# A change to a kernel

A Trainium2 kernel in raw Bass. Each change is traced through the code before it is run; then its result is given, and at the end why.

## The inputs

From the reference program:

~~~python
kernel_name = 'mk_early_fusion_d2_tok_img512_r4_e7622a'
~~~

The reference program's inputs, by name, type and shape:

~~~text
x: float32 [16, 3, 96, 96]
txt: float32 [16, 512, 128]
L0_tok_w: float32 [128, 768]
L0_tok_b: float32 [128]
L0_attn_W1: float32 [128, 640]
L0_attn_b1: float32 [640]
L0_attn_W2: float32 [256, 128]
L0_attn_b2: float32 [128]
L0_attn_gamma: float32 [2, 128]
L0_attn_beta: float32 [2, 128]
L0_attn_norm_scale: float32 []
L0_ffn_W_router: float32 [128, 32]
L0_ffn_b_router: float32 [32]
L0_ffn_W_up: float32 [8, 128, 341]
L0_ffn_b_up: float32 [8, 341]
L0_ffn_W_down: float32 [32, 341, 128]
L0_ffn_b_down: float32 [32, 128]
L1_attn_Wqkv: float32 [384, 128]
L1_attn_gamma: float32 [384]
L1_attn_beta: float32 [384]
L1_attn_Wproj: float32 [128, 128]
L1_attn_bproj: float32 [128]
L1_ffn_ln_scale: float32 [128]
L1_ffn_ln_bias: float32 [128]
L1_ffn_shared_in_w: float32 [512, 128]
L1_ffn_shared_out_w: float32 [128, 256]
L1_ffn_shared_out_b: float32 [128]
L1_ffn_expert_in_w: float32 [512, 128]
L1_ffn_expert_out_weight: float32 [8, 128, 256]
L1_ffn_expert_out_bias: float32 [8, 128]
L1_ffn_group_gate_w: float32 [2, 128]
L1_ffn_expert_gate_w: float32 [8, 128]
L1_ffn_group_bias: float32 [2]
L1_ffn_expert_bias: float32 [8]
~~~

## The kernel

This version passes the check below. Parts that the changes do not touch are left out, as marked.

~~~python
import concourse.bass as bass
from concourse import mybir
from contextlib import ExitStack
import numpy as np
F32 = mybir.dt.float32
BF16 = mybir.dt.bfloat16
I32 = mybir.dt.int32
F32R = mybir.dt.float32r
ALU = mybir.AluOpType
ACT = mybir.ActivationFunctionType
AX = mybir.AxisListType
B = 16
P = 128
TEXT = 512
PATCHES = 36
S = TEXT + PATCHES
NT = B * S
HALF = S // 2
# ... lines 19 to 22 left out
NGRP = 4
SEG = NT // NGRP
SEGP = -(-SEG // 32) * 32
TOPK = NT // NE
BLK = 8
CUTS = 2
# ... lines 29 to 43 left out
TILES = -(-NT // CH) * CT
CHUNKS = TILES // CT
NTP = TILES * P
# ... lines 47 to 51 left out
    at = 0
# ... lines 53 to 60 left out
LN_TOTALS = {"centred": lambda n: 8 * NGRP, "evacuated": lambda n: 8 * NGRP, "squared": lambda n: 2 * NGRP,
             "var": lambda n: NGRP, "std": lambda n: NGRP * n, "rstd": lambda n: 3 * NGRP * n,
             "bc": lambda n: 4 * NGRP * n, "scaled": lambda n: 4 * NGRP * n, "joined": lambda n: 4 * NGRP * (n - 1), "eps": lambda n: n}
# ... lines 64 to 67 left out
def layernorm(nc, k, H, XN, variants, tag, gain=None):
    sets = NGRP
    with ExitStack() as st:
        sb = lambda n, s, d: st.enter_context(nc.sbuf_tensor(f"{tag}_{n}", s, d))
        ps = lambda n, s: st.enter_context(nc.psum_tensor(f"{tag}_{n}", s, F32))
        nv = len(variants)
        sq = [sb(f"square{g}", [P, S], F32) for g in range(NGRP)]
        rstd = [sb(f"rstd{v}", [P, HALF], F32) for v in range(nv)]
        rstd_parts = [[[sb(f"rstd{v}{part}{i}", [P, HALF], F32R) for part in range(2)] for v in range(nv)] for i in range(2)]
        eps = [sb(f"eps{v}", [P, 1], F32) for v in range(nv)]
        xc_ps = [ps(f"centred{j}", [P, 512]) for j in range(3)]
        var_ps = ps("var", [P, 512])
        bc_ps = [ps(f"bcast{j}", [P, 2, 512]) for j in range(2)]
        centred, evacuated, squared, var_done, std_done, rstd_done, bc_done, scaled, joined, eps_set = (
            k["ln_sems"][n][0] for n in LN_TOTALS)
        (centred0, evacuated0, squared0, var0, std0, rstd0, bc0, scaled0, joined0, eps0) = (k["ln_sems"][n][1] for n in LN_TOTALS)
        for n, total in LN_TOTALS.items():
            k["ln_sems"][n][1] += total(nv)
        for_h = [sb(f"for_h{g}", [P, S], F32) for g in range(NGRP)] if nv == 2 else None
        block = st.enter_context(nc.Block())
        def tokens(t, i, g, j):
            at = (g * NGRP + i) * S + j * HALF
            return t[:, at:at + HALF]
        def whole(t, i, g):
            at = (g * NGRP + i) * S
            return t[:, at:at + S]
        @block.tensor
        def _(pe):
            def center(i, n):
                c = 8 * i + n
                if c >= 3:
                    pe.wait_ge(evacuated, evacuated0 + c - 2)
                nc.tensor.matmul(xc_ps[c % 3][:, 0:HALF], k["center"][:], tokens(H, i, n // 2, n % 2),
                                 start=True, stop=True).then_inc(centred, 1)
# ... lines 102 to 110 left out
                        last = nc.tensor.matmul(var_ps[32 * g:32 * g + 32, 0:HALF], k["mean_rows"][:, j, :],
                                                sq[g][:, j * HALF:(j + 1) * HALF], start=j == 0, stop=j == 1)
# ... lines 113 to 122 left out
                        last = nc.tensor.matmul(bc_ps[m % 2][:, j, 0:HALF], k["pick_wide"][:, g, j, :],
                                                rstd_parts[i % 2][v][part][:], start=part == 0, stop=part == 1)
# ... lines 125 to 155 left out
            def square(i, g):
                pool.wait_ge(evacuated, evacuated0 + 8 * i + 2 * g + 2)
                if i > 0:
                    pool.wait_ge(var_done, var0 + i)
                nc.gpsimd.tensor_tensor(sq[g][:], whole(XN, i, g), whole(XN, i, g), ALU.mult).then_inc(squared, 1)
# ... lines 161 to 214 left out
        sem = lambda n: nc.alloc_semaphore(f"in_{n}")
# ... lines 216 to 221 left out
        img_in, text_in, const_in, embedded, evacuated, bias_in, cut, laid = (
            sem(n) for n in ("image", "text", "const", "embedded", "evacuated", "bias", "cut", "laid"))
        half = B * PATCHES // 2
        Hb = H[:, 0:NT].rearrange("p (b s) -> p b s", b=B)
        block = st.enter_context(nc.Block())
# ... lines 227 to 248 left out
        def _(act):
            for name, src in consts:
                act.dma_start(k[name][:], x[src]).then_inc(const_in, 16)
            act.wait_ge(const_in, 16 * len(consts))
            at, _ = COLS["tok_b"]
            for j in range(2):
                act.wait_ge(embedded, j + 1)
                nc.scalar.activation(Hb[:, 8 * j:8 * j + 8, 0:PATCHES],
                                     emb[j][:, 0:half].rearrange("p (b s) -> p b s", b=8),
                                     ACT.Identity, bias=k["cols"][:, at:at + 1]).then_inc(evacuated, 1)
        @block.tensor
        def _(pe):
            pe.wait_ge(img_in, 32)
            for j in range(2):
                for t in range(TOK_K):
                    last = nc.tensor.matmul(emb[j][:, 0:half], tok_w[:, t, :], patches[:, t, j * half:(j + 1) * half],
                                            start=t == 0, stop=t == TOK_K - 1)
                last.then_inc(embedded, 1)
# ... lines 267 to 281 left out
                nc.vector.tensor_scalar(k["pick_wide"][:, g], k["pick_row"][:], 0.0, None, ALU.mult).then_inc(cut, 1)
            dve.wait_ge(cut, 6 + NGRP)
            for g in range(NGRP):
                nc.vector.tensor_copy(k["pick_wide"][32 * g:32 * g + 32, g], k["pick_row"][32 * g:32 * g + 32])
    nc.clear_and_free_semaphores([img_in, text_in, const_in, embedded, evacuated, bias_in, cut, laid])
def gated_attention(nc, k, x, H, HN, moe_d):
    used = []
    with ExitStack() as st:
        sb = lambda n, s, d=F32: st.enter_context(nc.sbuf_tensor(f"ga_{n}", s, d))
        ps = lambda n, s: st.enter_context(nc.psum_tensor(f"ga_{n}", s, F32))
        sem = lambda n: used.append(nc.alloc_semaphore(f"ga_{n}")) or used[-1]
        cos = sb("cos", [P, 3, S])
        sin = sb("sin", [P, 3, 2, S])
        GAP = 32
# ... lines 296 to 321 left out
        met, hs_low, qk_low, w_cut = sem("met"), sem("hs_low"), sem("qk_low"), sem("w_cut")
# ... lines 323 to 340 left out
        block = st.enter_context(nc.Block())
# ... lines 342 to 666 left out
        sb = lambda n, s, d=F32: st.enter_context(nc.sbuf_tensor(n, s, d))
# ... lines 668 to 684 left out
def router_norm(nc, k, H, XN, T, PR, keys, desc, half_expert):
    sets = NGRP
    NB32 = SEGP // 32
    first_block = [i * S // 32 for i in range(sets)] + [NB32]
    with ExitStack() as st:
        sb = lambda n, s, d=F32: st.enter_context(nc.sbuf_tensor(f"ln2_{n}", s, d))
        ps = lambda n, s: st.enter_context(nc.psum_tensor(f"ln2_{n}", s, F32))
# ... lines 692 to 695 left out
        sq = [sb(f"square{g}", [P, S]) for g in range(NGRP)]
        rstd = sb("rstd", [P, HALF])
        rstd_parts = [[sb(f"rstd{part}{i}", [P, HALF], F32R) for part in range(2)] for i in range(2)]
        eps = sb("eps", [P, 1])
        xc_ps = [ps(f"centred{j}", [P, 512]) for j in range(2)]
        var_ps = ps("var", [P, 512])
        bc_ps = [ps(f"bcast{j}", [P, 2, 512]) for j in range(2)]
# ... lines 703 to 705 left out
        block = st.enter_context(nc.Block())
        def tokens(t, i, g, j):
            at = (g * NGRP + i) * S + j * HALF
            return t[:, at:at + HALF]
        def whole(t, i, g):
            at = (g * NGRP + i) * S
            return t[:, at:at + S]
# ... lines 713 to 722 left out
        def _(pe):
            def center(i, n):
                c = 8 * i + n
                if c >= 2:
                    pe.wait_ge(evacuated, c - 1)
                nc.tensor.matmul(xc_ps[c % 2][:, 0:HALF], k["center"][:], tokens(H, i, n // 2, n % 2),
                                 start=True, stop=True).then_inc(centred, 1)
            def variance(i):
# ... lines 731 to 738 left out
                        last = nc.tensor.matmul(var_ps[32 * g:32 * g + 32, 0:HALF], k["mean_rows"][:, j, :],
                                                sq[g][:, j * HALF:(j + 1) * HALF], start=j == 0, stop=j == 1)
                last.then_inc(var_done, 1)
            def broadcast(i, g):
                m = 4 * i + g
                if g == 0:
                    pe.wait_ge(rstd_done, 3 * i + 3)
                if m >= 2:
                    pe.wait_ge(scaled, m - 1)
                for j in range(2):
                    for half in range(2):
                        last = nc.tensor.matmul(bc_ps[m % 2][:, j, 0:HALF], k["pick_wide"][:, g, j, :],
                                                rstd_parts[i % 2][half][:], start=half == 0, stop=half == 1)
                last.then_inc(bc_done, 1)
# ... lines 753 to 825 left out
        def _(pool):
            def square(i, g):
                pool.wait_ge(evacuated, 8 * i + 2 * g + 2)
                if i > 0:
                    pool.wait_ge(var_done, i)
                nc.gpsimd.tensor_tensor(sq[g][:], whole(XN, i, g), whole(XN, i, g), ALU.mult).then_inc(squared, 1)
# ... lines 832 to 850 left out
        def _(dve):
# ... lines 852 to 856 left out
            def invert(i):
                dve.wait_ge(std_done, i + 1)
                nc.vector.reciprocal(rstd[:], rstd[:]).then_inc(rstd_done, 1)
                dve.wait_ge(rstd_done, 3 * i + 1)
                part_high, part_low = rstd_parts[i % 2]
                nc.vector.tensor_copy(part_high[:], rstd[:]).then_inc(rstd_done, 1)
                dve.wait_ge(rstd_done, 3 * i + 2)
                nc.vector.tensor_tensor(part_low[:], rstd[:], part_high[:], ALU.subtract).then_inc(rstd_done, 1)
            def scale(i):
                for g in range(NGRP):
                    m = 4 * i + g
                    dve.wait_ge(bc_done, m + 1)
                    if g % 2 == 0:
                        dve.wait_ge(squared, 2 * i + g // 2 + 1)
                    nc.vector.tensor_tensor(
                        whole(XN, i, g).rearrange("p (a b) -> p a b", a=2),
                        whole(XN, i, g).rearrange("p (a b) -> p a b", a=2),
                        bc_ps[m % 2][:, :, 0:HALF], ALU.mult).then_inc(scaled, 1)
# ... lines 875 to 879 left out
            def total(i):
                dve.wait_ge(exps, i + 1)
                link(nc.vector.tensor_reduce(at(sm, i), blocks(i), AX.X, ALU.add))
                link(nc.vector.reciprocal(at(rs, i), at(sm, i)))
                dve.sem_inc(summed, 1)
# ... lines 885 to 916 left out
def choose_tokens(nc, k, x, XN, T, PR, keys, desc, half_expert, rows_d, slots_d, gather_idx, scatter_idx, used):
    with ExitStack() as st:
        sb = lambda n, s, d=F32: st.enter_context(nc.sbuf_tensor(f"ct_{n}", s, d))
        ps = lambda n, s: st.enter_context(nc.psum_tensor(f"ct_ps_{n}", s, F32))
        sem = lambda n: used.append(nc.alloc_semaphore(f"ct_s_{n}")) or used[-1]
# ... lines 922 to 944 left out
        high = sb("high", [P, CUTS, BLK])
# ... lines 946 to 968 left out
        SCALE = 2.0 ** 40
# ... lines 970 to 978 left out
        block = st.enter_context(nc.Block())
# ... lines 980 to 1113 left out
        def _(act):
# ... lines 1115 to 1120 left out
            for c in range(CUTS):
                last = nc.scalar.activation(above[:, c * WIDE:(c + 1) * WIDE], PR[:, c * WIDE:(c + 1) * WIDE], ACT.Sign, bias=neg_thr[:],
                                            scale=SCALE, accum_out=balance[:, c:c + 1])
# ... lines 1124 to 1132 left out
        def _(pe):
            def total(i, counted, summed):
                pe.wait_ge(counted, i + 1)
                nc.tensor.matmul(tot[:, 0:1], k["same_expert"][:], cnt[:], start=True, stop=True).then_inc(summed, 1)
# ... lines 1137 to 1166 left out
        def _(sp):
            whole = SEG // 32
# ... lines 1169 to 1199 left out
def run_experts(nc, k, x, gather_idx, scatter_idx, rows_d, y_d):
    with ExitStack() as st:
        sb = lambda n, s, d=F32: st.enter_context(nc.sbuf_tensor(f"ex_{n}", s, d))
        ps = lambda n, s: st.enter_context(nc.psum_tensor(f"ex_ps_{n}", s, F32))
        sem = lambda n: st.enter_context(nc.semaphore(f"ex_s_{n}"))
# ... lines 1205 to 1223 left out
        turned, xt_out, up_done, hid_done, down_done, tile_done, y_out, y_free, padded, shared = (
            sem(n) for n in ("turned", "xt_out", "up_done", "hid_done", "down_done", "tile_done", "y_out", "y_free", "padded", "shared"))
        sums = y_d.rearrange("c r d -> (c r) d")
        block = st.enter_context(nc.Block())
# ... lines 1228 to 1241 left out
        def _(pool):
            of = {t: e for e in range(NE) for t in fresh[e]}
            confirmed = [0]
            def gather(t):
                nc.gpsimd.indirect_dma_start(out=rows[t % NR][:], out_offset=None, in_=rows_d,
                                             in_offset=bass.IndirectOffsetOnAxis(ap=gather_idx[:, t:t + 1], axis=0)).then_inc(landed[of[t] % RING], 16)
            def confirm(until):
# ... lines 1249 to 1251 left out
                if n > 0:
                    pool.sem_inc(y_free, n)
# ... lines 1254 to 1269 left out
        def _(pe):
# ... lines 1271 to 1286 left out
            def project_down(e):
# ... lines 1288 to 1302 left out
                else:
                    pe.wait_ge(tile_done, last_tile[e] + 1)
                    pe.sem_inc(down_done, 1)
# ... lines 1306 to 1313 left out
        def _(act):
            at, _ = COLS["up_b"]
            act.wait_ge(padded, 1)
            for e in range(NE):
                act.wait_ge(turned, e + 1)
                n = len(fresh[e]) * P
                nc.scalar.activation(xt[:, fresh[e][0] * P:fresh[e][0] * P + n], xt_ps[e % 2][:, 0:n], ACT.Copy).then_inc(xt_out, 1)
                if e >= 2:
                    act.wait_ge(down_done, e - 1)
                for f, (_, m) in enumerate(FT):
                    act.wait_ge(up_done, 3 * e + f + 1)
                    bias = k["cols"][0:m, at + e // 4 * 3 + f:at + e // 4 * 3 + f + 1]
                    nc.scalar.activation(hid[e % 2][0:m, f, P:P + TOPK], up_ps[0:m, f, 0:TOPK], ACT.Silu, bias=bias).then_inc(hid_done, 1)
# ... lines 1327 to 1350 left out
def add_rows(nc, k, H, y_d):
    with ExitStack() as st:
        sem = lambda n: st.enter_context(nc.semaphore(f"ar_{n}"))
        NBUF = 4
        rows = [[st.enter_context(nc.sbuf_tensor(f"ar_rows{p}{q}", [P, 5, P], F32)) for q in range(2)] for p in range(NBUF)]
        out_ps = [st.enter_context(nc.psum_tensor(f"ar_ps{p}", [P, 2, 512], F32)) for p in range(NBUF)]
        turned, summed, joined = sem("turned"), sem("summed"), sem("joined")
        loaded = [sem(f"loaded{p}") for p in range(NBUF)]
        tail = S - 4 * P
        block = st.enter_context(nc.Block())
        @block.sync
        def _(sp):
            sp.sem_inc(turned, NBUF)
            with sp.Fori(0, B // NBUF) as i:
                for p in range(NBUF):
                    c = NBUF * i + p
                    sp.wait_ge(turned, c + 1)
                    for q in range(2):
                        at = c * S
                        sp.dma_start(rows[p][q][:, 0:4, :], y_d[q][bass.ds(at, 4 * P), :].rearrange("(t p) d -> p t d", p=P)).then_inc(loaded[p], 16)
                        sp.dma_start(rows[p][q][0:tail, 4, :], y_d[q][bass.ds(at + 4 * P, tail), :]).then_inc(loaded[p], 16)
        @block.gpsimd
        def _(pool):
            with pool.Fori(0, B // NBUF) as i:
                for p in range(NBUF):
                    pool.wait_ge(loaded[p], 64 * i + 64)
                    for n, t in ((P, slice(0, 4)), (tail, slice(4, 5))):
                        last = nc.gpsimd.tensor_tensor(rows[p][0][0:n, t], rows[p][0][0:n, t], rows[p][1][0:n, t], ALU.add)
                    last.then_inc(joined, 1)
        @block.tensor
        def _(pe):
            pe.sem_inc(summed, NBUF)
            with pe.Fori(0, B // NBUF) as i:
                for p in range(NBUF):
                    c = NBUF * i + p
                    pe.wait_ge(joined, c + 1)
                    pe.wait_ge(summed, c + 1)
                    for t in range(4):
                        nc.tensor.transpose(out_ps[p][:, 0, t * P:(t + 1) * P], rows[p][0][:, t, :], k["ident"][:])
                    nc.tensor.transpose(out_ps[p][:, 1, 0:tail], rows[p][0][0:tail, 4, :], k["ident"][0:tail, 0:tail]).then_inc(turned, 1)
        @block.vector
        def _(dve):
            with dve.Fori(0, B // NBUF) as i:
                for p in range(NBUF):
                    c = NBUF * i + p
                    dve.wait_ge(turned, NBUF + c + 1)
                    for at, n, bank in ((0, 4 * P, 0), (4 * P, tail, 1)):
                        hb = H[:, bass.ds(c * S + at, n)]
                        last = nc.vector.tensor_tensor(hb, hb, out_ps[p][:, bank, 0:n], ALU.add)
# ... lines 1400 to 1405 stand in the diff
        QKV = sb("qkv", [P, 3, NT])
# ... lines 1407 to 1450 stand in the diff
            act.sem_inc(kept, NQ)
            with act.Fori(0, B // NQ) as i:
# ... lines 1453 to 1459 stand in the diff
            act.wait_ge(stats_done, 1)
# ... lines 1461 to 1521 stand in the diff
        sem = lambda n: st.enter_context(nc.semaphore(f"at_s_{n}"))
        QA = 256
        QR = S - 2 * QA
        KT = 5
        STEPS = 2 * KT
        TAIL = S - 4 * P
        AGAIN = 64
        TWICE = AGAIN + TAIL
        LAST = STEPS - 1
        qs = sb("qs", [P, S], BF16)
        vs = sb("vs", [P, 4 * P + TWICE], BF16)
        vsum = [sb(f"vsum{m}", [P, 1]) for m in range(3)]
        ks = [sb(f"ks{m}", [P, S], BF16) for m in range(3)]
        qm = [sb(f"qm{m}", [P, HEADS, S], BF16) for m in range(3)]
        vv = [sb(f"vv{m}", [P, KT, 2 * P], BF16) for m in range(3)]
        spare = k["down_b3"][:, 0:8 * QA].rearrange("p (h g n) -> p h g n", h=2, g=2)
# ... lines 1538 to 1543 left out
        w3 = sb("w3", [P, 3, P], BF16)
# ... lines 1545 to 1548 left out
        slot = [st.enter_context(nc.psum_tensor(f"at_slot{n}", [P, 2, 512], F32)) for n in range(3)]
        out_ps = [st.enter_context(nc.psum_tensor(f"at_out{j}", [P, 512], F32)) for j in range(2)]
        (w_in, cut, q_rect, k_rect, v_rect, q_lift, k_lift, v_lift, q_spiked, q_ready, k_ready, v_ready, sum_ready, s_ps, by_dve, by_act,
         o_done, vt_ps, v_pos, v_neg, out_relu, out_lift, out_spiked, proj_ps, resid, ready, met, met_act, met_pe) = (sem(n) for n in (
            "w_in", "cut", "q_rect", "k_rect", "v_rect", "q_lift", "k_lift", "v_lift", "q_spiked", "q_ready", "k_ready", "v_ready", "sum_ready",
            "scores", "by_dve", "by_act", "o_done", "vt", "v_pos", "v_neg", "out_relu", "out_lift", "out_spiked", "proj", "resid", "ready",
            "met", "met_act", "met_pe"))
# ... lines 1556 to 1559 left out
        block = st.enter_context(nc.Block())
        def raw(c, b):
            return QKV[:, c, bass.ds(b * S, S)]
# ... lines 1563 to 1582 left out
        def _(sp):
            sp.dma_start(w, x["wproj"]).then_inc(w_in, 16)
            sp.dma_start(headmask[:], x["headmask"]).then_inc(w_in, 16)
        @block.tensor
        def _(pe):
            def score(b, m, T, half, first=False):
# ... lines 1589 to 1598 left out
                pe.sem_inc(met_pe, 1)
# ... lines 1600 to 1609 left out
            def weigh(b, m, T):
# ... lines 1611 to 1619 left out
                pe.sem_inc(met_pe, 1)
# ... lines 1621 to 1670 left out
        def _(act):
            def clip_high(b, m, T, first=False):
# ... lines 1673 to 1677 left out
                act.sem_inc(met_act, 1)
                if T < LAST:
                    r = TWICE if T == 4 else P
                    nc.scalar.activation(to[0:r], of[0:r], ACT.Relu, bias=four[0:r], scale=-1.0).then_inc(by_act, 1)
                else:
                    nc.scalar.activation(to[:, :, 0:2 * QR * KT], of[:, :, 0:2 * QR * KT], ACT.Relu, bias=four[:], scale=-1.0).then_inc(by_act, 1)
# ... lines 1684 to 1689 left out
            def rectify(b, c, done):
                nc.scalar.activation(raw(c, b), raw(c, b), ACT.Relu, bias=up_shift[:, c:c + 1], scale=up_scale[:, c:c + 1]).then_inc(done, 1)
            def out_rectify(b, m, j):
# ... lines 1693 to 1696 left out
                act.sem_inc(met_act, 1)
# ... lines 1698 to 1721 left out
        def lift(eng, dst, of, by):
            return eng.tensor_scalar(dst, of, by, MAGIC, ALU.mult, ALU.add)
# ... lines 1724 to 1819 left out
                nc.vector.scalar_tensor_tensor(hb, out_ps[j][:, 0:width(j)], k["cols"][:, at:at + 1], hb, ALU.add, ALU.add).then_inc(resid, 1)
# ... lines 1821 to 1866 left out
def last_ffn(nc, k, x, H, out):
    with ExitStack() as st:
        sb = lambda n, s, d=F32: st.enter_context(nc.sbuf_tensor(f"ff_{n}", s, d))
        F = sb("tokens", [P, NTP])
# ... lines 1871 to 1873 left out
        high = {n: sb(f"{n}_high", s, F32R) for n, s in shapes.items()}
        low = {n: sb(f"{n}_low", s, F32R) for n, s in shapes.items()}
        last_norm(nc, k, x, H, F, GL, high, low)
        mix_experts(nc, k, H, F, GL, high, low, out)
def last_norm(nc, k, x, H, F, GL, high, low):
    sets = NGRP
    a, eps_value = 1.0 + 1e-5, 1e-10
    groups = [(t, min(16, TILES - t)) for t in range(0, TILES, 16)]
    with ExitStack() as st:
        sb = lambda n, s, d=F32: st.enter_context(nc.sbuf_tensor(f"ln4_{n}", s, d))
        ps = lambda n, s: st.enter_context(nc.psum_tensor(f"ln4_{n}", s, F32))
        sem = lambda n: st.enter_context(nc.semaphore(f"ln4_s_{n}"))
        sq = [sb(f"square{g}", [P, S]) for g in range(NGRP)]
        rstd = sb("rstd", [P, HALF])
        rstd_parts = [[sb(f"rstd{part}{i}", [P, HALF], F32R) for part in range(2)] for i in range(2)]
        eps = sb("eps", [P, 1])
        gates = sb("gates", [P, 32])
        weights = {n: sb(n, list(t.shape)) for n, t in high.items()}
        xc_ps = [ps(f"centred{j}", [P, 512]) for j in range(2)]
        var_ps = ps("var", [P, 512])
        bc_ps = [ps(f"bcast{j}", [P, 2, 512]) for j in range(2)]
        logits_ps = [ps("logits_ps", [P, 512]), var_ps]
        centred, evacuated, squared, var_done, std_done, rstd_done, bc_done, scaled, eps_set = (
            sem(n) for n in ("centred", "evacuated", "squared", "var", "std", "rstd", "bc", "scaled", "eps"))
        gates_in, loaded, affine, gated, turned, split, padded = (sem(n) for n in ("gates_in", "loaded", "affine", "gated", "turned", "split", "padded"))
        block = st.enter_context(nc.Block())
        def tokens(t, i, g, j):
            at = (i * NGRP + g) * S + j * HALF
            return t[:, at:at + HALF]
        def whole(t, i, g):
            at = (i * NGRP + g) * S
            return t[:, at:at + S]
        @block.sync
        def _(sp):
            for name in weights:
                sp.dma_start(weights[name][:], x[name]).then_inc(loaded, 16)
            sp.wait_ge(padded, 1)
            sp.dma_start(gates[:, 0:10], x["gates"]).then_inc(gates_in, 16)
            sp.wait_ge(loaded, 16 * len(weights))
            sp.wait_ge(gates_in, 16)
        @block.tensor
        def _(pe):
            def center(i, n):
                c = 8 * i + n
                if c >= 2:
                    pe.wait_ge(evacuated, c - 1)
                nc.tensor.matmul(xc_ps[c % 2][:, 0:HALF], k["center"][:], tokens(H, i, n // 2, n % 2),
                                 start=True, stop=True).then_inc(centred, 1)
            def variance(i):
# ... lines 1923 to 1930 left out
                        last = nc.tensor.matmul(var_ps[32 * g:32 * g + 32, 0:HALF], k["mean_rows"][:, j, :],
                                                sq[g][:, j * HALF:(j + 1) * HALF], start=j == 0, stop=j == 1)
                last.then_inc(var_done, 1)
            def broadcast(i, g):
                m = 4 * i + g
                if g == 0:
                    pe.wait_ge(rstd_done, 3 * i + 3)
                if m >= 2:
                    pe.wait_ge(scaled, m - 1)
                for j in range(2):
                    for part in range(2):
                        last = nc.tensor.matmul(bc_ps[m % 2][:, j, 0:HALF], k["pick_wide"][:, g, j, :],
                                                rstd_parts[i % 2][part][:], start=part == 0, stop=part == 1)
                last.then_inc(bc_done, 1)
            def gate(n):
                t, count = groups[n]
# ... lines 1947 to 1978 left out
        def _(act):
            def bend(i, g):
                act.wait_ge(scaled, 4 * i + g + 1)
                at, bt = COLS["ln_scale"][0], COLS["ln_bias"][0]
                nc.scalar.activation(whole(F, i, g), whole(F, i, g), ACT.Identity, bias=k["cols"][:, bt:bt + 1],
                                     scale=k["cols"][:, at:at + 1]).then_inc(affine, 1)
# ... lines 1985 to 2006 left out
        def _(pool):
# ... lines 2008 to 2011 left out
            def square(i, g):
                pool.wait_ge(evacuated, 8 * i + 2 * g + 2)
                if i > 0:
                    pool.wait_ge(var_done, i)
                nc.gpsimd.tensor_tensor(sq[g][:], whole(F, i, g), whole(F, i, g), ALU.mult).then_inc(squared, 1)
# ... lines 2017 to 2033 left out
        def _(dve):
            def invert(i):
                dve.wait_ge(std_done, i + 1)
                nc.vector.reciprocal(rstd[:], rstd[:]).then_inc(rstd_done, 1)
                dve.wait_ge(rstd_done, 3 * i + 1)
                part_high, part_low = rstd_parts[i % 2]
                nc.vector.tensor_copy(part_high[:], rstd[:]).then_inc(rstd_done, 1)
                dve.wait_ge(rstd_done, 3 * i + 2)
                nc.vector.tensor_tensor(part_low[:], rstd[:], part_high[:], ALU.subtract).then_inc(rstd_done, 1)
            def scale(i):
                for g in range(NGRP):
                    m = 4 * i + g
                    dve.wait_ge(bc_done, m + 1)
                    if g % 2 == 0:
                        dve.wait_ge(squared, 2 * i + g // 2 + 1)
                    nc.vector.tensor_tensor(
                        whole(F, i, g).rearrange("p (a b) -> p a b", a=2),
                        whole(F, i, g).rearrange("p (a b) -> p a b", a=2),
                        bc_ps[m % 2][:, :, 0:HALF], ALU.mult).then_inc(scaled, 1)
            def turn(n):
                t, count = groups[n]
# ... lines 2055 to 2067 left out
def mix_experts(nc, k, H, F, GL, high, low, out):
    with ExitStack() as st:
        sb = lambda n, s, d=F32: st.enter_context(nc.sbuf_tensor(f"mx_{n}", s, d))
        sem = lambda n: st.enter_context(nc.semaphore(f"mx_s_{n}"))
# ... lines 2072 to 2074 left out
        es, tmp, pr, sel = (sb(n, [P, TILES, 4]) for n in ("chosen", "tmp", "probs", "sel"))
        beats = sb("beats", [P, TILES, 6])
        step, shifted, exps, counted = (sem(n) for n in ("step", "shifted", "exps", "counted"))
# ... lines 2078 to 2090 left out
        high_done, low_done, f_high, f_low, stored, met = (sem(n) for n in ("high", "low", "f_high", "f_low", "stored", "met"))
# ... lines 2092 to 2108 left out
        def _(sp):
            with sp.Fori(0, CHUNKS - 1) as c:
                sp.wait_ge(added, 2 * c + 3)
                sp.sem_inc(met, 1)
                sp.dma_start(out[:, bass.ds(c * CH, CH)], H[:, bass.ds(c * CH, CH)]).then_inc(stored, 16)
            sp.wait_ge(added, 2 * (CHUNKS - 1) + 3)
            sp.dma_start(out[:, (CHUNKS - 1) * CH:NT], H[:, (CHUNKS - 1) * CH:NT]).then_inc(stored, 16)
            sp.wait_ge(stored, 16 * CHUNKS)
        @block.tensor
        def _(pe):
            def project(c, p, s):
# ... lines 2120 to 2125 left out
                for ps, at in ((a_ps, 0), (b_ps, 2)):
                    for f in range(2):
                        cols = slice((at + f) * P, (at + f + 1) * P)
# ... lines 2129 to 2131 left out
            def experts(c, p, t):
                if t == 0:
                    pe.wait_ge(low_done, 2 * c + 1)
                tokens = slice(t * P, (t + 1) * P)
                for a in range(2):
                    pe.wait_ge(weighed, 6 * c + 2 * t + a + 1)
                    for f in range(2):
                        cols = slice(a * 512, (a + 1) * 512)
# ... lines 2140 to 2172 left out
            pe.sem_inc(cnt_ps, 1)
# ... lines 2174 to 2178 left out
        def _(act):
            def swish(c, s):
                act.wait_ge(projected, 2 * c + 1 + (s == "S"))
                nc.scalar.activation(silu[s][:], a_ps[:, :, 0:CH], ACT.Silu).then_inc(silu_done, 1)
            def body(c, p, first, final):
# ... lines 2184 to 2186 left out
                nc.scalar.activation(cnt_t[:], r_ps[0:NEX + 1, 0:CH], ACT.Copy).then_inc(cnt_out, 1)
# ... lines 2188 to 2195 left out
        def _(pool):
            def keep(c):
                pool.wait_ge(cnt_ps, c + 1)
                nc.gpsimd.tensor_copy(cnt_b[:], cnt[:, bass.ds(c * CT, CT), :]).then_inc(cnt_kept, 1)
            def f_low_part(c, p):
                pool.wait_ge(f_high, c + 1)
                nc.gpsimd.tensor_tensor(f_parts[p][1][:], F[:, bass.ds(c * CH, CH)], f_parts[p][0][:], ALU.subtract).then_inc(f_low, 1)
            def hid_low_part(c, p, s):
                pool.wait_ge(high_done, 2 * c + 1 + (s == "S"))
                nc.gpsimd.tensor_tensor(h[s][p][1][:], hid[s][:], h[s][p][0][:], ALU.subtract).then_inc(low_done, 1)
# ... lines 2206 to 2217 left out
            pool.wait_ge(counted, 3)
            loop(pool, body)
        @block.vector
        def _(dve):
            def f_high_part(c, p):
                if not (isinstance(c, int) and c < 2):
                    dve.wait_ge(projected, 2 * c - 2)
                nc.vector.tensor_copy(f_parts[p][0][:], F[:, bass.ds(c * CH, CH)]).then_inc(f_high, 1)
# ... lines 2226 to 2260 left out
            def route():
# ... lines 2262 to 2269 left out
                nc.vector.tensor_tensor(tmp[:], GL[:, :, 6:10], wide(s, 4), ALU.mult)
                link(nc.vector.tensor_tensor(es[:], GL[:, :, 2:6], wide(ns, 4), ALU.mult))
                link(nc.vector.tensor_tensor(es[:], es[:], tmp[:], ALU.add))
                link(nc.vector.tensor_reduce(mx[:], es[:], AX.X, ALU.max))
                nc.vector.tensor_tensor(es[:], es[:], wide(mx, 4), ALU.subtract).then_inc(shifted, 1)
                dve.wait_ge(exps, 1)
                link(nc.vector.tensor_reduce(tot[:], es[:], AX.X, ALU.add))
                link(nc.vector.reciprocal(tot[:], tot[:]))
# ... lines 2278 to 2286 left out
                nc.vector.tensor_tensor(sel[:, :, 1], won[0], won[3], ALU.subtract)
                link(nc.vector.tensor_tensor(sel[:, :, 0], won[0], won[1], ALU.add))
                nc.vector.tensor_tensor(sel[:, :, 3], sel[:, :, 3], won[5], ALU.add)
                nc.vector.tensor_tensor(sel[:, :, 2], sel[:, :, 2], won[5], ALU.subtract)
                nc.vector.tensor_tensor(sel[:, :, 1], sel[:, :, 1], won[4], ALU.subtract)
# ... lines 2292 to 2299 left out
                link(nc.vector.reciprocal(tot[:], tot[:]))
# ... lines 2301 to 2304 left out
                nc.vector.tensor_tensor(cnt[:, :, 0:4], sel[:], wide(ns, 4), ALU.mult).then_inc(counted, 1)
                nc.vector.tensor_tensor(cnt[:, :, 4:8], sel[:], wide(s, 4), ALU.mult).then_inc(counted, 1)
                nc.vector.memset(cnt[:, :, 8:9], 1.0).then_inc(counted, 1)
            dve.sem_inc(weighed, 2)
            dve.sem_inc(added, 1)
            f_high_part(0, 0)
            f_high_part(1, 1)
            route()
            loop(dve, body)
            add(CHUNKS - 1)
def build(nc, x, out):
    with ExitStack() as ctx:
        sb = lambda n, s, d=F32: ctx.enter_context(nc.sbuf_tensor(n, s, d))
        H = sb("H", [P, NTP])
        k = {"center": sb("center_sb", [P, P]), "mean_rows": sb("mean_rows_sb", [P, 2, 32]), "pick_row": sb("pick_row_sb", [P, 2, P]),
             "pick_wide": sb("pick_wide", [P, NGRP, 2, P], F32R),
             "cols": sb("cols_sb", [P, NCOLS]), "ident": sb("ident_sb", [P, P]), "ones_bf": sb("ones_bf", [P, P], BF16), "b1_v3": sb("b1_v3", [P, EXPAND], BF16),
             "down_b3": sb("down_b3", [P, NE * P], BF16),
             "same_expert": sb("same_expert_sb", [P, P]), "earlier_group": sb("earlier_group_sb", [P, P]),
             "router": sb("router_sb", [P, NE]), "group_row": sb("group_row_sb", [P, 4]), "lanes": sb("lanes_sb", [P, BLK]),
             "owner": sb("owner_sb", [P, 2, NE - 1]), "odd": sb("odd_sb", [P, TILES])}
        k["ln2_sems"] = {n: ctx.enter_context(nc.semaphore(f"ln2_{n}")) for n in LN2_SEMS}
        k["ln_sems"] = {n: [ctx.enter_context(nc.semaphore(f"ln_{n}")), 0] for n in LN_TOTALS}
        moe_d = (nc.dram_tensor("token_rows", [NROWS, ROWW], F32, kind="Internal").ap(),
                 nc.dram_tensor("moe_sums", [2, NROWS, P], F32, kind="Internal").ap(),
                 nc.dram_tensor("expert_slots", [PLANES * LIST_ROWS, BLK], I32, kind="Internal").ap())
        with ExitStack() as st:
            k["W1"] = st.enter_context(nc.sbuf_tensor("W1_sb", [P, 5 * P], F32))
            k["W2"] = st.enter_context(nc.sbuf_tensor("W2_sb", [P, 2, P], F32))
            load_inputs(nc, x, k, H)
            HN = st.enter_context(nc.sbuf_tensor("HN", [P, NT], F32))
            layernorm(nc, k, H, HN, [(1.0, 1e-5), (1.0 + 1e-6, 1e-11)], "ln1",
                      gain=k["cols"][:, COLS["norm"][0]:COLS["norm"][0] + 1])
            gated_attention(nc, k, x, H, HN, moe_d)
        moe_first(nc, k, x, H, moe_d)
        spiking_attention(nc, k, x, H)
        last_ffn(nc, k, x, H, out)
def _arrays(inp):
    f = np.float32
    a = {}
    img = np.asarray(inp["x"]).reshape(B, 3, 6, 16, 6, 16).transpose(1, 3, 5, 0, 2, 4)
# ... lines 2346 to 2356 left out
    parts = {
# ... lines 2358 to 2361 left out
        "router_b": np.tile(np.asarray(inp["L0_ffn_b_router"]), NGRP)[:, None],
# ... lines 2363 to 2367 left out
    a["cols"] = np.concatenate([parts[n] for n in COLS], axis=1)
    a["wqkv"] = np.asarray(inp["L1_attn_Wqkv"]).T
# ... lines 2370 to 2381 left out
    a["center"] = (np.eye(P) - 1.0 / P).astype(f)
    a["mean_rows"] = np.broadcast_to((np.arange(32)[None] // 16 == np.arange(2)[:, None]) / P, (P, 2, 32)).astype(f)
# ... lines 2384 to 2422 left out
~~~

## The check

Each version is built for the chip and then run in the instruction-level simulator with its race detector on. The run must end, and the outputs must be finite and agree with the reference within bounds. A version can fail by a data race, a semaphore race, a deadlock, NaN or inf, wrong values, a read of memory that it has not written, or a refusal by the build. The simulator fills memory that was never written with NaN and refuses most reads of bytes that still belong to an earlier tile. The race detector takes semaphore waits and drains, with what follows from them, as order. Queue order serves between TensorE's matmuls and transposes, except in the row-tile case below; on another engine it does not order a compute instruction's write after an earlier compute instruction's read, whatever the distance. It also counts as data races, when nothing orders them, two engines on one PSUM bank and 32-partition quadrant, reads included; two matmuls from different row tiles of one tiling mode into one bank and quadrant; and two Pool instructions in which different Q7 cores both read or both write the same 16 partitions, the cores being counted from each operand's start partition. A wait on an engine's compute instruction covers its earlier compute instructions. Most reads of SBUF or PSUM bytes last written under another tensor's name are refused, padding included.

## Change 1, to the kernel above

~~~diff
--- before.py
+++ after.py
@@ -1400,6 +1400,153 @@
                     last.then_inc(summed, 1)
 MAGIC = float(1 << 23)
 UPWARD = 1.0 + 2.0 ** -23
+def spike_norm(nc, k, x, H, XN, spikes, w3):
+    sets, nv, tag, LAG = NGRP, 1, "ln3", 3
+    with ExitStack() as st:
+        sb = lambda n, s, d: st.enter_context(nc.sbuf_tensor(f"{tag}_{n}", s, d))
+        ps = lambda n, s: st.enter_context(nc.psum_tensor(f"{tag}_{n}", s, F32))
+        sq = [sb(f"square{g}", [P, S], F32) for g in range(NGRP)]
+        rstd = sb("rstd", [P, HALF], F32)
+        rstd_parts = [[sb(f"rstd{part}{i}", [P, HALF], F32R) for part in range(2)] for i in range(2)]
+        eps = sb("eps", [P, 1], F32)
+        w = sb("w", [P, 3 * P], F32)
+        xc_ps = [ps(f"centred{j}", [P, 512]) for j in range(3)]
+        var_ps = ps("var", [P, 512])
+        bc_ps = [ps(f"bcast{j}", [P, 2, 512]) for j in range(2)]
+        centred, evacuated, squared, var_done, std_done, rstd_done, bc_done, scaled, joined, eps_set = (
+            k["ln_sems"][n][0] for n in LN_TOTALS)
+        (centred0, evacuated0, squared0, var0, std0, rstd0, bc0, scaled0, joined0, eps0) = (k["ln_sems"][n][1] for n in LN_TOTALS)
+        for n, total in LN_TOTALS.items():
+            k["ln_sems"][n][1] += total(nv)
+        w_in, cut, lifted = (st.enter_context(nc.semaphore(f"ln3_{n}")) for n in ("w_in", "cut", "lifted"))
+        block = st.enter_context(nc.Block())
+        def tokens(t, i, g, j):
+            at = (g * NGRP + i) * S + j * HALF
+            return t[:, at:at + HALF]
+        def whole(t, i, g):
+            at = (g * NGRP + i) * S
+            return t[:, at:at + S]
+        @block.sync
+        def _(sp):
+            sp.dma_start(w[:], x["wqkv"]).then_inc(w_in, 16)
+        @block.tensor
+        def _(pe):
+            def center(i, n):
+                c = 8 * i + n
+                if c >= 3:
+                    pe.wait_ge(evacuated, evacuated0 + c - 2)
+                nc.tensor.matmul(xc_ps[c % 3][:, 0:HALF], k["center"][:], tokens(H, i, n // 2, n % 2),
+                                 start=True, stop=True).then_inc(centred, 1)
+            def variance(i):
+                for g in range(NGRP):
+                    if g % 2 == 0:
+                        pe.wait_ge(squared, squared0 + 2 * i + g // 2 + 1)
+                    else:
+                        pe.wait_ge(evacuated, evacuated0 + 8 * i + 2 * g + 2)
+                    if g == 0 and i > 0:
+                        pe.wait_ge(std_done, std0 + nv * i)
+                    for j in range(2):
+                        last = nc.tensor.matmul(var_ps[32 * g:32 * g + 32, 0:HALF], k["mean_rows"][:, j, :],
+                                                sq[g][:, j * HALF:(j + 1) * HALF], start=j == 0, stop=j == 1)
+                last.then_inc(var_done, 1)
+            def broadcast(i, vg):
+                g = vg
+                m = 4 * i + g
+                if g == 0:
+                    pe.wait_ge(rstd_done, rstd0 + 3 * i + 3)
+                if m >= 2:
+                    pe.wait_ge(scaled, scaled0 + m - 1)
+                for j in range(2):
+                    for part in range(2):
+                        last = nc.tensor.matmul(bc_ps[m % 2][:, j, 0:HALF], k["pick_wide"][:, g, j, :],
+                                                rstd_parts[i % 2][part][:], start=part == 0, stop=part == 1)
+                last.then_inc(bc_done, 1)
+            for n in range(8):
+                center(0, n)
+            variance(0)
+            for t in range(sets + 1):
+                for n in range(8):
+                    if t + 1 < sets:
+                        center(t + 1, n)
+                    if t >= 1 and (n + 1) * nv % 2 == 0:
+                        broadcast(t - 1, (n + 1) * nv // 2 - 1)
+                if t + 1 < sets:
+                    variance(t + 1)
+        @block.scalar
+        def _(act):
+            act.wait_ge(eps_set, eps0 + nv)
+            for i in range(sets):
+                for n in range(8):
+                    g, j = divmod(n, 2)
+                    c = 8 * i + n
+                    act.wait_ge(centred, centred0 + c + 1)
+                    last = nc.scalar.activation(tokens(XN, i, g, j), xc_ps[c % 3][:, 0:HALF], ACT.Copy)
+                    if g % 2 == 1:
+                        last = nc.scalar.activation(sq[g][:, j * HALF:(j + 1) * HALF], xc_ps[c % 3][:, 0:HALF], ACT.Square)
+                    last.then_inc(evacuated, 1)
+                act.wait_ge(var_done, var0 + i + 1)
+                if i > 0:
+                    act.wait_ge(rstd_done, rstd0 + 3 * nv * i)
+                nc.scalar.activation(rstd[:], var_ps[:, 0:HALF], ACT.Sqrt, bias=eps[:], scale=1.0).then_inc(std_done, 1)
+        @block.gpsimd
+        def _(pool):
+            def square(i, g):
+                pool.wait_ge(evacuated, evacuated0 + 8 * i + 2 * g + 2)
+                if i > 0:
+                    pool.wait_ge(var_done, var0 + i)
+                nc.gpsimd.tensor_tensor(sq[g][:], whole(XN, i, g), whole(XN, i, g), ALU.mult).then_inc(squared, 1)
+            def lift(i, g):
+                pool.wait_ge(scaled, scaled0 + 4 * i + g + 1)
+                nc.gpsimd.tensor_scalar(whole(XN, i, g), whole(XN, i, g), UPWARD, MAGIC, ALU.mult, ALU.add).then_inc(lifted, 1)
+            square(0, 0)
+            square(0, 2)
+            for t in range(sets + 1):
+                for g in (0, 2):
+                    if t + 1 < sets:
+                        square(t + 1, g)
+                    if t >= 1:
+                        lift(t - 1, g)
+                        lift(t - 1, g + 1)
+        @block.vector
+        def _(dve):
+            def invert(i):
+                dve.wait_ge(std_done, std0 + i + 1)
+                n = rstd0 + 3 * i
+                nc.vector.reciprocal(rstd[:], rstd[:]).then_inc(rstd_done, 1)
+                dve.wait_ge(rstd_done, n + 1)
+                high, low = rstd_parts[i % 2]
+                nc.vector.tensor_copy(high[:], rstd[:]).then_inc(rstd_done, 1)
+                dve.wait_ge(rstd_done, n + 2)
+                nc.vector.tensor_tensor(low[:], rstd[:], high[:], ALU.subtract).then_inc(rstd_done, 1)
+            def scale(i, g):
+                m = 4 * i + g
+                dve.wait_ge(bc_done, bc0 + m + 1)
+                if g % 2 == 0:
+                    dve.wait_ge(squared, squared0 + 2 * i + g // 2 + 1)
+                dst = whole(XN, i, g).rearrange("p (a b) -> p a b", a=2)
+                nc.vector.scalar_tensor_tensor(dst, dst, 0.0, bc_ps[m % 2][:, :, 0:HALF], ALU.max, ALU.mult).then_inc(scaled, 1)
+            def land(n):
+                i, g = divmod(n, NGRP)
+                dve.wait_ge(lifted, n + 1)
+                nc.vector.tensor_scalar(whole(spikes, i, g), whole(XN, i, g), MAGIC, 4.0, ALU.subtract, ALU.min)
+            nc.vector.memset(eps[:], 1e-5).then_inc(eps_set, 1)
+            dve.wait_ge(w_in, 16)
+            for part in range(3):
+                nc.vector.tensor_copy(w3[:, part, :], w[:]).then_inc(cut, 1)
+                dve.wait_ge(cut, 2 * part + 1)
+                nc.vector.tensor_tensor(w[:], w[:], w3[:, part, :], ALU.subtract).then_inc(cut, 1)
+                dve.wait_ge(cut, 2 * part + 2)
+            invert(0)
+            for t in range(1, sets + 1):
+                if t < sets:
+                    invert(t)
+                for g in range(NGRP):
+                    n = NGRP * (t - 1) + g
+                    scale(t - 1, g)
+                    if n >= LAG:
+                        land(n - LAG)
+            for n in range(B - LAG, B):
+                land(n)
 def spiking_attention(nc, k, x, H):
     with ExitStack() as st:
         sb = lambda n, s, d=F32: st.enter_context(nc.sbuf_tensor(f"sa_{n}", s, d))
@@ -1407,44 +1554,36 @@
         scale = sb("scale", [P, 3])
         shift = sb("shift", [P, 3])
         with ExitStack() as lnst:
-            XN = lnst.enter_context(nc.sbuf_tensor("XN3", [P, NT], F32))
-            layernorm(nc, k, H, XN, [(1.0, 1e-5)], "ln3")
-            project_qkv(nc, k, x, XN, QKV, scale, shift)
+            spikes = lnst.enter_context(nc.sbuf_tensor("spikes", [P, NT], BF16))
+            w3 = lnst.enter_context(nc.sbuf_tensor("w3", [P, 3, 3 * P], BF16))
+            spike_norm(nc, k, x, H, QKV[:, 0, :], spikes, w3)
+            project_qkv(nc, k, spikes, w3, QKV, scale, shift)
         attend(nc, k, x, H, QKV, scale, shift)
-def project_qkv(nc, k, x, XN, QKV, scale, shift):
+def project_qkv(nc, k, spikes, w3, QKV, scale, shift):
     with ExitStack() as st:
         sb = lambda n, s, d=F32: st.enter_context(nc.sbuf_tensor(f"pq_{n}", s, d))
         sem = lambda n: st.enter_context(nc.semaphore(f"pq_s_{n}"))
-        w = sb("w", [P, 3 * P])
-        w3 = sb("w3", [P, 3, 3 * P], BF16)
-        spikes = [sb(f"spikes{p}", [P, S], BF16) for p in range(2)]
         stats = sb("stats", [P, 3, 2 * B, 6])
         mv = sb("mv", [P, 3, 2])
         eps = sb("eps", [P, 1])
         tmp = sb("tmp", [P, 3])
         NQ = 4
         q_ps = [st.enter_context(nc.psum_tensor(f"pq_ps{n}", [P, 2, 512], F32)) for n in range(NQ)]
-        w_in, cut, clipped, spiked, projected, kept, counted, met, stats_done, std_done = (
-            sem(n) for n in ("w_in", "cut", "clipped", "spiked", "projected", "kept", "counted", "met", "stats", "std"))
+        projected, kept, counted, met, normed, stats_done, std_done = (
+            sem(n) for n in ("projected", "kept", "counted", "met", "normed", "stats", "std"))
         block = st.enter_context(nc.Block())
-        @block.sync
-        def _(sp):
-            sp.dma_start(w[:], x["wqkv"]).then_inc(w_in, 16)
         @block.tensor
         def _(pe):
-            pe.sem_inc(projected, 1)
-            pe.wait_ge(cut, 7)
             with pe.Fori(0, B // NQ) as i:
                 for m in range(NQ):
-                    c = NQ * i + m
-                    pe.wait_ge(spiked, 2 * c + 2)
                     for t in range(3):
-                        n = 3 * c + t
+                        n = 3 * (NQ * i + m) + t
                         pe.wait_ge(kept, n + 1)
+                        pe.sem_inc(met, 1)
                         for j in range(2):
                             for part in range(3):
                                 last = nc.tensor.matmul(q_ps[(3 * m + t) % NQ][:, j, 0:HALF], w3[:, part, t * P:(t + 1) * P],
-                                                        spikes[m % 2][:, j * HALF:(j + 1) * HALF], start=part == 0, stop=part == 2)
+                                                        spikes[:, bass.ds((NQ * i + m) * S + j * HALF, HALF)], start=part == 0, stop=part == 2)
                         last.then_inc(projected, 1)
         @block.scalar
         def _(act):
@@ -1453,7 +1592,7 @@
                 for m in range(NQ):
                     for t in range(3):
                         n = 3 * (NQ * i + m) + t
-                        act.wait_ge(projected, n + 2)
+                        act.wait_ge(projected, n + 1)
                         act.sem_inc(met, 1)
                         nc.scalar.activation(QKV[:, t, bass.ds((NQ * i + m) * S, S)].rearrange("p (a b) -> p a b", a=2),
                                              q_ps[(3 * m + t) % NQ][:, :, 0:HALF], ACT.Copy).then_inc(kept, 1)
@@ -1461,61 +1600,31 @@
             nc.scalar.activation(tmp[:], mv[:, :, 1], ACT.Sqrt, bias=eps[:], scale=1.0).then_inc(std_done, 1)
         @block.vector
         def _(dve):
-            dve.wait_ge(w_in, 16)
-            for part in range(3):
-                nc.vector.tensor_copy(w3[:, part, :], w[:]).then_inc(cut, 1)
-                dve.wait_ge(cut, 2 * part + 1)
-                nc.vector.tensor_tensor(w[:], w[:], w3[:, part, :], ALU.subtract).then_inc(cut, 1)
-                dve.wait_ge(cut, 2 * part + 2)
-            nc.vector.memset(eps[:], 1e-5).then_inc(cut, 1)
-            def spike(c, p):
-                xb = XN[:, bass.ds(c * S, S)]
-                nc.vector.tensor_scalar(xb, xb, 4.0, 0.0, ALU.min, ALU.max).then_inc(clipped, 1)
-                dve.wait_ge(clipped, c + 1)
-                dve.wait_ge(projected, 3 * c - 2)
-                dve.sem_inc(met, 1)
-                nc.vector.tensor_scalar(xb, xb, UPWARD, MAGIC, ALU.mult, ALU.add).then_inc(spiked, 1)
-                dve.wait_ge(spiked, 2 * c + 1)
-                nc.vector.tensor_scalar(spikes[p][:], xb, MAGIC, None, ALU.subtract).then_inc(spiked, 1)
-            def count(c, m):
-                for t in range(3):
-                    n = 3 * c + t
-                    dve.wait_ge(kept, NQ + n + 1)
-                    dve.sem_inc(met, 1)
-                    for j in range(2):
-                        last = nc.vector.bn_stats(stats[:, t, bass.ds(2 * c + j, 1), :].rearrange("p a b -> p (a b)"),
-                                                  QKV[:, t, bass.ds(c * S + j * HALF, HALF)])
-                    last.then_inc(counted, 1)
-            def first_spike(c, p):
-                xb = XN[:, c * S:(c + 1) * S]
-                nc.vector.tensor_scalar(xb, xb, 4.0, 0.0, ALU.min, ALU.max).then_inc(clipped, 1)
-                dve.wait_ge(clipped, c + 1)
-                nc.vector.tensor_scalar(xb, xb, UPWARD, MAGIC, ALU.mult, ALU.add).then_inc(spiked, 1)
-                dve.wait_ge(spiked, 2 * c + 1)
-                nc.vector.tensor_scalar(spikes[p][:], xb, MAGIC, None, ALU.subtract).then_inc(spiked, 1)
-            first_spike(0, 0)
-            with dve.Fori(0, B // NQ - 1) as i:
+            nc.vector.memset(eps[:], 1e-5)
+            with dve.Fori(0, B // NQ) as i:
                 for m in range(NQ):
-                    spike(NQ * i + m + 1, (m + 1) % 2)
-                    count(NQ * i + m, m)
-            for m in range(NQ):
-                c = B - NQ + m
-                if c + 1 < B:
-                    spike(c + 1, (m + 1) % 2)
-                count(c, m)
+                    c = NQ * i + m
+                    for t in range(3):
+                        n = 3 * c + t
+                        dve.wait_ge(kept, NQ + n + 1)
+                        dve.sem_inc(met, 1)
+                        for j in range(2):
+                            last = nc.vector.bn_stats(stats[:, t, bass.ds(2 * c + j, 1), :].rearrange("p a b -> p (a b)"),
+                                                      QKV[:, t, bass.ds(c * S + j * HALF, HALF)])
+                        last.then_inc(counted, 1)
             dve.wait_ge(counted, 3 * B)
             for t in range(3):
                 last = nc.vector.bn_aggr(mv[:, t, :], stats[:, t].rearrange("p a b -> p (a b)"))
             last.then_inc(stats_done, 1)
             dve.wait_ge(std_done, 1)
             g0, b0 = COLS["bn_gamma"][0], COLS["bn_beta"][0]
-            nc.vector.reciprocal(tmp[:], tmp[:]).then_inc(cut, 1)
-            dve.wait_ge(cut, 8)
-            nc.vector.tensor_tensor(scale[:], tmp[:], k["cols"][:, g0:g0 + 3], ALU.mult).then_inc(cut, 1)
-            dve.wait_ge(cut, 9)
-            nc.vector.tensor_tensor(tmp[:], mv[:, :, 0], scale[:], ALU.mult).then_inc(cut, 1)
-            dve.wait_ge(cut, 10)
-            nc.vector.tensor_tensor(shift[:], k["cols"][:, b0:b0 + 3], tmp[:], ALU.subtract).then_inc(cut, 1)
+            nc.vector.reciprocal(tmp[:], tmp[:]).then_inc(normed, 1)
+            dve.wait_ge(normed, 1)
+            nc.vector.tensor_tensor(scale[:], tmp[:], k["cols"][:, g0:g0 + 3], ALU.mult).then_inc(normed, 1)
+            dve.wait_ge(normed, 2)
+            nc.vector.tensor_tensor(tmp[:], mv[:, :, 0], scale[:], ALU.mult).then_inc(normed, 1)
+            dve.wait_ge(normed, 3)
+            nc.vector.tensor_tensor(shift[:], k["cols"][:, b0:b0 + 3], tmp[:], ALU.subtract).then_inc(normed, 1)
 def attend(nc, k, x, H, QKV, scale, shift):
     with ExitStack() as st:
         sb = lambda n, s, d=F32: st.enter_context(nc.sbuf_tensor(f"at_{n}", s, d))
~~~

### Trace

1. The hunks, in order.
 - New `spike_norm`: buffers `sq`, `rstd`, `rstd_parts`, `eps`, `w`; PSUM `xc_ps` (3 banks), `var_ps` (1), `bc_ps` (2x2); the shared `ln_sems` plus `w_in`, `cut`, `lifted`.
 - `spiking_attention`: `XN3` gives way to bf16 `spikes` and `w3`; the norm works in `QKV[:, 0, :]`.
 - `project_qkv`: DMA, weight cut and spiking leave. PE reads `spikes` at `bass.ds`; `projected` loses its head start of 1; PE increments `met`.
 - ACT waits `projected` at n + 1.
 - DVE: one full `Fori` of `bn_stats`; `normed` replaces the tail of `cut`; the `eps` memset loses its increment.

2. Space. `XN3` cost 8768 x 4 = 35072 bytes per partition. The new pair costs 17536 + 3 x 384 x 2 = 19840. `w` (1536) moves into the norm's scope, whose total still falls. PSUM: 3 + 1 + 4 = 8 banks in the norm, and 4 x 2 = 8 in the projection. Both fit.

3. Do the shared counters match their declared totals? With nv = 1: centred 32, evacuated 32, squared 8 (Pool at g = 0 and 2, four sets), var 4, std 4, rstd 3 x 4 = 12, bc 16, scaled 16, joined 0, eps 1. Each block of code gives exactly that. Every wait adds its base (`std0 + i + 1`, `rstd0 + 3 * i`, and so on), while `lifted` is new and starts at 0.

4. ACT evacuation. c = 0, 1, 2 go to three `xc_ps` banks; PE at c = 3 waits evacuated 1, at c = 31 waits 29. For odd g the increment sits on the Square, the second read of the bank, so both reads are covered. ACT overwrites odd `sq` at i = 1 only after `var_done` >= 1. Pool's even `sq` has `var_done` >= i. Variance i waits `squared` 2i + 1 and 2i + 2 for even g, and `evacuated` 8i + 4 and 8i + 8 for odd g. `var_ps` is rewritten only after `std_done` i, and `rstd` only after `rstd_done` 3i, the low part's completion. These all hold.

5. Are `rstd_parts` overwritten while PE reads them? `invert(2)` writes set 0, which `broadcast(0, *)` read. DVE runs it at t = 2, after `scale(0, 3)` waited bc 4. `invert(3)` follows `scale(1, 3)`, bc 8. `bc_ps[m % 2]` is rewritten after scaled m - 1, meaning scale m - 2 is done. No overlap remains.

6. Three engines touch each XN segment. ACT writes it; Pool `square` reads even g after evacuated 8i + 2g + 2; DVE `scale` rewrites it. For g = 0 the wait is squared 2i + 1, for g = 2 it is 2i + 2, each the right square. Odd g has no Pool reader, and bc follows from rstd, std, var and evacuated. Pool `lift` then writes in place behind scaled 4i + g + 1. Is its write ordered after its own earlier square read? Queue order on Pool would not serve, but square, `squared`, scale, `scaled`, lift is a semaphore chain. DVE `land` waits lifted n + 1, and lifts issue as (i,0), (i,1), (i,2), (i,3), so the count names the right segment. Both Pool operands start at partition 0, so each Q7 core stays on its own partitions, as the Trainium skill's GPSIMD page maps them.

7. Can the new Pool/DVE loop deadlock? At t = 1 Pool does square(2,0), needing evacuated 18 and var 2. PE has finished variance(1) and issues center(2,0), center(2,1), whose waits are evacuated 14 and 15. center(2,3), c = 19, needs evacuated 17; ACT gets there after sqrt(1), which needs rstd 3 from `invert(0)`. DVE does invert(1), scale(0,0) to scale(0,3); bc 4 comes after center(2,7), which needs evacuated 21. Then land(0) needs lifted 1, which follows square(2,0). Pool's square(2,2) follows lift(0,0) and lift(0,1), needing scaled 2, which DVE gives before it waits in invert(2) for std 3. So variance(2) gets squared 6.
 A middle trip t = 2: scale(1,0) then land(1), lifted 2; scale(1,1) then land(2), lifted 3; square(3,2) sits behind lift(1,1), scaled 6, while land(2) needs only lifts issued earlier. Last: t = 4 lands 9 to 12, then 13, 14, 15, whose lifts need scaled 14, 15 and 16, already issued. The order is acyclic.

8. Arithmetic. Before: rstd multiply, clip to [0, 4], UPWARD and MAGIC, subtract. Now max(x, 0) times a positive rstd, the same rounding, then min 4 at the end. Rounding is monotone and 4 is an integer, so min after rounding equals min before it. Values 0 to 4 are exact in bf16. `scalar_tensor_tensor` has one PSUM tensor input and writes SBUF. Pool touches only SBUF.

9. Weight cut. `w3[:, 0]` copy gives cut 1, subtract gives 2, and so on to 6; each step waits for the one before, so `w` is never rewritten under a pending read. `w` arrives by DMA, waited at 16. All three planes are written under the name `w3`, which lives in `lnst` beyond the norm. The last `land` has no increment and PE reads `spikes` in the next block. The passing `load_inputs` likewise ends a block with an unincremented write to `pick_wide` that PE reads in a later one; the block end likely orders such a write.

10. Projection. n = 3 (4i + m) + t = 12i + 3m + t, bank n % 4. `kept` starts at NQ = 4: PE at n = 0 to 3 passes, n = 4 waits 5, ACT's first copy, which read bank 0; n = 47 waits 48, copy 43, bank 3. ACT at n waits projected n + 1, and the removed head start matches the changed constant. ACT overwrites QKV plane 0, whose norm contents were last read by `land` in the earlier block; PE reads `spikes` instead. PE's address runs to 15 x 548 + 274 + 274 = 8768 = NT, in bounds.
 `met` takes increments from three engines, yet no wait reads it, so that cannot become a semaphore race.

11. DVE tail. `bn_stats` at n waits kept 4 + n + 1, 52 at the end, equal to 4 + 48. `counted` reaches 48 = 3 x 16. Does ACT's Sqrt read an unordered `eps`? It waits `stats_done`, on a DVE instruction later than the memset, and that wait covers earlier ones. `normed` goes 1, 2, 3 with matching waits; `mv` is ordered by `stats_done` and `std_done`.

12. Weighing. No printed line leaves a fault. The riskiest access is Pool's in-place `lift` beside its own `square`, closed by `dve.wait_ge(squared, ...)` before `scaled`. The next is `eps` without its increment, closed by `act.wait_ge(stats_done, 1)`. Residual risk lies in the builder's treatment of PE's register addresses. A pass is expected.

Verdict before the run: it passes the check (chance of passing: 88 in 100).

### Result

The version failed with a semaphore race.

~~~text
SemaphoreRace: SP (I-5968) increments semaphore 129:ln3_w_in from 0 to 16 but is not ordered after Pool (I-5964), which cleared it: on hardware the increment may land before that and be discarded.
~~~

## Trying a fix

The message pairs SP's instruction I-5968, the `wqkv` load that raises `ln3_w_in` from 0 to 16, with Pool's I-5964, which cleared semaphore 129. `spike_norm` allocates `w_in`, `cut` and `lifted` afresh right after `moe_first`, so 129 is likely a number freed there; the clear itself is not printed. SP starts its load without a wait, so nothing places the increment after the clear. DVE's `cut` depends only on `w_in`, and is as exposed. The old norm used `ln_sems`, held from `build`; the line that enters `nc.semaphore` set the fault off. A wait on Pool before the load would order this one, but the three semaphores would still be released just before `project_qkv` allocates its own. Holding them in `build` removes this meeting, and that release as well.

~~~diff
--- before.py
+++ after.py
@@ -1419,5 +1419,5 @@
         for n, total in LN_TOTALS.items():
             k["ln_sems"][n][1] += total(nv)
-        w_in, cut, lifted = (st.enter_context(nc.semaphore(f"ln3_{n}")) for n in ("w_in", "cut", "lifted"))
+        w_in, cut, lifted = k["ln3_sems"]
         block = st.enter_context(nc.Block())
         def tokens(t, i, g, j):
@@ -2435,4 +2435,5 @@
         k["ln2_sems"] = {n: ctx.enter_context(nc.semaphore(f"ln2_{n}")) for n in LN2_SEMS}
         k["ln_sems"] = {n: [ctx.enter_context(nc.semaphore(f"ln_{n}")), 0] for n in LN_TOTALS}
+        k["ln3_sems"] = [ctx.enter_context(nc.semaphore(f"ln3_{n}")) for n in ("w_in", "cut", "lifted")]
         moe_d = (nc.dram_tensor("token_rows", [NROWS, ROWW], F32, kind="Internal").ap(),
                  nc.dram_tensor("moe_sums", [2, NROWS, P], F32, kind="Internal").ap(),
~~~

The three semaphores belong to no earlier phase, start at 0 and serve one call, so their waits keep their counts. The norm again neither takes nor releases a number between `moe_first` and `project_qkv`, and its block stands between the clear and the next allocation, as before the change. Three more semaphores stay live throughout. Shifted numbering elsewhere or a hidden data race remains possible, but a pass is likely. Chance of passing: 83 in 100.

The patched version passed the check.

The pass confirms that holding the three semaphores from `build` cures the fault with no wait added; the patched version was not run on a chip. It gives up three numbers for the whole kernel. That 129 was freed in `moe_first` is a guess at left-out lines. The release just before `project_qkv` was never run alone, and `last_norm` and `mix_experts`, which likewise allocate in succession, pass; no other printed place is shown to need mending.

## Why change 1 failed

The rule comes from the message: an increment has to be ordered after the clear of its semaphore, or it may land first and be discarded.

Before the change `w_in` was also taken locally and raised without a wait, but in `project_qkv`, behind the whole `layernorm` block on the long-held `ln_sems`. That block or its end likely ordered the clear; the lines that would show it are not printed.

A run on a chip could fail: with all or part of the 16 lost, `dve.wait_ge(w_in, 16)` would not pass and the kernel would hang.

The trace in hindsight. Step 9 fell short. It said "`w` arrives by DMA, waited at 16" and examined only the consumer side of `w_in`, assuming a settled 0 when SP raised it. Step 3 likewise accepted that `lifted` "is new and starts at 0" without asking what orders that 0; Pool raises `lifted` itself, so the same question mattered more for `w_in`. Step 1 listed the names, but no step asked what the acquisition line implies. Step 12's "No printed line leaves a fault" was therefore false.

The printed code gave a hint, though not a decisive one: `layernorm` takes its semaphores from `k["ln_sems"]`, and `ln2_sems` are acquired once in `build` too. The three `ln3_` names departed from this, and `w_in` fed a DMA issued with no wait. Yet `last_norm` takes `loaded` locally and its SP block also opens with such a DMA, and it passes; what decides is whether the clear is ordered before the increment. The precedent of the old `project_qkv` could not settle it, because the change moved the load to directly after `moe_first`, apart from buffer allocations.

Step 10 reasoned falsely about `met`: it said that "no wait reads it, so that cannot become a semaphore race", but the reported race is between an increment and a clear and needs no wait.

To carry over. When a change acquires a semaphore in the middle of a kernel, find what orders its clear before the first increment, above all when that increment belongs to a DMA that opens a block with no wait before it.
